# A change to a kernel

A Trainium2 kernel in Tile for eight cores. Each change is traced through the code before it is run; then its result is given, and at the end why.

## The inputs

From the reference program:

~~~python
kernel_name = 'mk_seq_postln_d1_jaxref_r8_cc7ee3'
~~~

The reference program's inputs, by name, type and shape, before any split over the cores:

~~~text
L0_attn_x: bfloat16 [4, 1024, 128]
L0_attn_Wq: bfloat16 [128, 128]
L0_attn_bq: bfloat16 [128]
L0_attn_Wk: bfloat16 [128, 128]
L0_attn_bk: bfloat16 [128]
L0_attn_Wv: bfloat16 [128, 128]
L0_attn_bv: bfloat16 [128]
L0_attn_Wo: bfloat16 [128, 128]
L0_attn_bo: bfloat16 [128]
L0_attn_phase_modulators: bfloat16 [16, 16]
L0_attn_interference_weights: bfloat16 [16]
L0_ffn_router_w: bfloat16 [128, 9]
L0_ffn_router_b: bfloat16 [9]
L0_ffn_w1: bfloat16 [8, 128, 512]
L0_ffn_w2: bfloat16 [8, 512, 128]
~~~

## The kernel

This version passes the check below. Parts that the changes do not touch are left out, as marked.

~~~python
import math
import ml_dtypes
import numpy as np
from concourse import bass, mybir
N_CORES = 8
H, W, D = 16, 16, 8
E_DIM = 128
SEQ, QN = 1024, 512
KT = SEQ // 128
QC = QN // 128
J = 3
NE, F = 8, 512
EPS = 1e-5
LOG2E = 1.0 / math.log(2.0)
T_SCALE = LOG2E / math.sqrt(D) * 256.0
MAGIC = 12582912.0
TWO_PI = 2.0 * math.pi
TWO_PI_HI = 6.28125
PI_HI = 3.140625
KERR = 2.7e-18 * 1000000.0
LIMIT = (100.0 * 256.0 / T_SCALE) ** 2
VS = 32 * H
BF = mybir.dt.bfloat16
# ... lines 24 to 27 left out
ALU = mybir.AluOpType
ACT = mybir.ActivationFunctionType
AX = mybir.AxisListType
NT = 2 * H
AHEAD, SKEW, POOL_END, ACT_END, LATE = 1, 4, 3, 2, 0.5
PA_BUFS, UD_BUFS, UP_BUFS, NZ_BUFS, NM_BUFS = 4, 6, 3, 12, 3
GROUPS = ((0, 8), (8, 16), (16, 24), (24, 28), (28, 30), (30, 31), (31, 32))
def grp(T):
    return next(g for g in GROUPS if g[0] <= T < g[1])
def n_chunks(g):
    return 2 if g[1] - g[0] == 8 else 4
def plan():
    STEP, DT, LAT = 0.265, 0.02, 0.25
# ... lines 41 to 48 left out
    bufs = dict(ACT=PA_BUFS, DVE=UD_BUFS, POOL=UP_BUFS)
    owner, sc_free, rel = {}, [0.0, 0.0], []
    score_n, evac_n, full_prev = 0, 0, False
    norm_q, rb_out, wo_q, wo_cnt = [], [], [], 0
    nz_free, nm_free = NZ_BUFS, NM_BUFS
    pre = dict(PE=[], ACT=[], DVE=[], POOL=[])
    for j in range(J):
        pre["DVE"].append((("vscale", j), 2.3, 4.5 * j, None, False))
    pre["ACT"].append((("touch",), 1.4, 0.0, ("evac", 0, 3), False))
    for k, n in enumerate((9, 10, 11, 0, 1, 2, 3, 4, 5, 6, 7, 8)):
        pre["PE"].append((("proj", n), 0.25, 6.0 + 1.1 * k, None, True))
        pre["ACT"].append((("hi", n), 0.5, 0.0, ("proj", n), False))
        if n < 9:
            pre["DVE"].append((("lo", n), 0.66, 0.0, ("hi", n), False))
        else:
            pre["PE"].append((("nrm", n), 0.15, 0.0, ("hi", n), False))
# ... lines 65 to 67 left out
    nz_done, zc_done, norm_n = 0, 0, 0
    t = 0.0
    def have(key, lat=LAT):
        return key in done and done[key] + lat <= t
    def load(g, dur):
        soon = sum(1.0 if done["tile", k] <= t + dur + 0.3 else LATE for k in queue[g])
        return KT * soon + (KT - cur[g][1] if cur[g] else 0)
    def oldest():
        return min(k[0] for k in chans + lin)
    def pick(on_act, dur):
# ... lines 78 to 87 left out
        T = k[0]
# ... lines 89 to 97 left out
    def release_t16(k):
        h = k[0] // 2
        if not any(c[0] // 2 == h for c in chans + lin):
            done["t16", h] = max(free.values())
    def run(eng, dur, op, key=None):
        ops.append((t, len(ops), op))
        free[eng] = t + dur
        if key:
            done[key] = t + dur
    while wo_cnt < NT:
# ... lines 108 to 110 left out
        for eng in pre:
            if free[eng] <= t and pre[eng]:
                key, dur, t0, dep, sc = pre[eng][0]
                if t >= t0 and (dep is None or have(dep)):
                    ok = [x for x in sc_free if x <= t] if sc else [0]
                    if ok:
# ... lines 117 to 122 left out
                        if eng == "PE":
                            full_prev = True
        if free["ACT"] <= t:
            h, c = divmod(evac_n, 4)
            if nz_done < NT and have(("pv", nz_done)) and nz_free and not any(pre.values()):
                nz_free -= 1
                run("ACT", 0.48, ("nz", nz_done), ("nz", nz_done))
                nz_done += 1
            elif evac_n < 4 * H and have(("score", h, c)):
                run("ACT", 0.905, ("evac", h, c), ("evac", h, c))
# ... lines 133 to 142 left out
        if free["DVE"] <= t:
# ... lines 144 to 147 left out
            elif rb_out and have(("rb", rb_out[0])) and nm_free:
                T = rb_out.pop(0)
# ... lines 150 to 163 left out
        if free["PE"] <= t:
            h, c = divmod(score_n, 4)
            sc_ok = [x for x in sc_free if x <= t]
            op = None
            if score_n < 4 * H and sc_ok and (h < 2 or have(("t16", h - 2))):
                sc_free.remove(sc_ok[0])
                run("PE", 0.64, ("score", h, c), ("score", h, c))
                score_n += 1
                full_prev = True
            elif zc_done < nz_done and have(("nz", zc_done)) and (zc_done not in [g[0] for g in GROUPS] or zc_done == 0
# ... lines 174 to 177 left out
            elif norm_q and sc_ok and have(("recip", grp(norm_q[0])[0])) and (
                    len(rb_out) == 0 and (t - done.get(("norm", norm_q[0] - 1), 0) > 5 or nz_free < 3 or score_n == 4 * H)):
                T = norm_q.pop(0)
# ... lines 181 to 184 left out
            elif wo_q and have(("norm", wo_q[0])):
                T = wo_q.pop(0)
# ... lines 187 to 190 left out
            else:
                mms = []
                for g in range(4):
# ... lines 194 to 199 left out
                    if cur[g]:
                        k, kt = cur[g]
                        T = k[0]
# ... lines 203 to 229 left out
    ident = np.eye(128, dtype=np.float32)
# ... lines 231 to 234 left out
    for par in range(2):
# ... lines 236 to 239 left out
    tab = np.concatenate([sel, blk, seliw.reshape(128, -1)], 1)
# ... lines 241 to 243 left out
def input_shard_spec():
    return {"L0_attn_x": (("core_a", "core_b"), None, None)}
def kernel(tc, ins, outs):
    nc = tc.nc
    scales, shifts, tab_np, masks_np, ident_np = _tables()
    x = ins["L0_attn_x"]
    out = outs[0]
    ident_d = nc.inline_tensor(ident_np.astype(ml_dtypes.bfloat16))
    tab_d = nc.inline_tensor(tab_np)
    mask_d = nc.inline_tensor(masks_np.astype(np.float32))
    identf_d = nc.inline_tensor(ident_np)
    def row(name):
        return ins[name][:].rearrange("(o n) -> o n", o=1)
    half = nc.sync.partition_id() % 2
    with tc.sbuf_pool(name="const", bufs=1) as cp, \
            tc.psum_pool(name="ps", bufs=1) as pp, \
            tc.sbuf_pool(name="scores", bufs=1) as tp16:
        wp_cm = tc.sbuf_pool(name="work", bufs=1)
        wp = wp_cm.__enter__()
        sp_cm = tc.sbuf_pool(name="setup", bufs=1)
        sp = sp_cm.__enter__()
        xk = sp.tile([128, KT, E_DIM], BF, name="xk")
        ident = sp.tile([128, 128], BF, name="ident")
        pmb = sp.tile([128, W * H], BF, name="pmb")
        wraw = sp.tile([128, 3, 128], BF, name="wraw")
        braw = sp.tile([1, 3, 128], BF, name="braw")
        mask = cp.tile([128, 2], F32, name="mask")
        tab = sp.tile([128, tab_np.shape[1]], BF, name="tab")
        identf = cp.tile([128, 128], F32, name="identf")
        iw16 = sp.tile([16, 1], BF, name="iw16")
        bo = cp.tile([1, 128], BF, name="bo")
        xq = cp.tile([128, QC, E_DIM], BF, name="xq")
        rw = cp.tile([128, NE + 1], BF, name="rw")
        rb = cp.tile([1, NE + 1], BF, name="rb")
        nc.sync.dma_start(out=xk[:].rearrange("p (u c) e -> p u (c e)", u=2), in_=x[0].rearrange("(u p c) e -> p u (c e)", u=2, p=128))
        nc.scalar.dma_start(out=pmb[:], in_=ins["L0_attn_phase_modulators"][:, :].rearrange("w h -> (w h)").partition_broadcast(128))
        nc.sync.dma_start(out=ident[:], in_=ident_d[:, :])
        nc.scalar.dma_start(out=wraw[:, 0, :], in_=ins["L0_attn_Wq"][:, :])
        nc.sync.dma_start(out=wraw[:, 1, :], in_=ins["L0_attn_Wk"][:, :])
        nc.sync.dma_start(out=braw[:, 0, :], in_=row("L0_attn_bq"))
        nc.sync.dma_start(out=braw[:, 1, :], in_=row("L0_attn_bk"))
        nc.sync.dma_start(out=mask[:], in_=mask_d[:, :])
        nc.sync.dma_start(out=wraw[:, 2, :], in_=ins["L0_attn_Wv"][:, :])
        nc.sync.dma_start(out=braw[:, 2, :], in_=row("L0_attn_bv"))
        nc.sync.dma_start(out=tab[:], in_=tab_d[:, :])
        nc.sync.dma_start(out=identf[:], in_=identf_d[:, :])
        nc.sync.dma_start(out=iw16[:], in_=ins["L0_attn_interference_weights"][:].rearrange("(n o) -> n o", o=1))
        nc.sync.dma_start(out=bo[:], in_=row("L0_attn_bo"))
        nc.sync.dma_start(out=xq[:], in_=x[0, bass.ds(half * QN, QN), :].rearrange("(p c) e -> p c e", p=128))
        nc.sync.dma_start(out=rw[:], in_=ins["L0_ffn_router_w"][:, :])
        nc.sync.dma_start(out=rb[:], in_=row("L0_ffn_router_b"))
        woe = cp.tile([128, H, 128], BF, name="woe")
        wo_v = ins["L0_attn_Wo"][:, :].rearrange("(h d) e -> d h e", d=D)
        ENGINES = {mybir.EngineType.PE, mybir.EngineType.Activation, mybir.EngineType.DVE, mybir.EngineType.Pool}
        scratch = sp.tile([128, 1], F32, name="scratch")
        sel = cp.tile([128, 248], F32R, name="sel")
        selb = cp.tile([128, 16, 128], F32R, name="selb")
        fill = cp.tile([1, 2, 128], BF, name="fill")
        ones = cp.tile([1, 128], BF, name="ones")
        wpad = sp.tile([128, 2, 16, 4, 8], BF, name="wpad")
        bpad = sp.tile([1, 2, 16, 4, 8], BF, name="bpad")
        vst = cp.tile([128, J * KT * VS + 16], BF, name="vst")
        c2 = sp.tile([128, W * H], F32, name="c2")
        kk = sp.tile([128, W * H], F32, name="kk")
        cexp = cp.tile([128, W * H], F32, name="cexp")
        cdve = cp.tile([128, W * H], F32, name="cdve")
        xkT = sp.tile([128, SEQ], BF, name="xkT")
        bcol = cp.tile([128, 10], F32, name="bcol")
        mbc = cp.tile([128, 8], F32, name="mbc")
        QT = [cp.tile([128, QN], BF, name=f"QT{i}") for i in range(4)]
        KTt = [cp.tile([128, SEQ], BF, name=f"KT{i}") for i in range(4)]
        projs, his, sqs = {}, {}, {}
        half_pe = nc.tensor.partition_id() % 2
        xq_cols = xkT[:, bass.ds(half_pe * QN, QN)]
        def vblk(j, k0, k1, lo, hi):
            return vst[:, 16 + (j * KT + k0) * VS:16 + (j * KT + k1) * VS].rearrange("p (a m) -> p a m", m=32)[:, :, lo:hi]
        def wblk(n, i):
            return wpad[:, n, 4 * i:4 * i + 4].rearrange("p g r d -> p (g r d)")
        def pad_heads(eng, dst, src, n, h0, h1):
            eng.tensor_copy(dst[:, n, h0:h1], src[:, n, D * h0:D * h1].rearrange("p (h d) -> p h d", d=D).unsqueeze(2).to_broadcast([src.shape[0], h1 - h0, 4, D]))
        def emit_proj(n):
            if n < 9:
                i, m, cc = n // 3 + 1, min(n % 3, 1), max(n % 3 - 1, 0)
                w_ = wblk(m, i)
            else:
                i, m, cc = 0, min(n - 9, 1), max(n - 10, 0)
                w_ = wraw[:, m, :]
            projs[n] = pp.tile([128, 512], F32, name="pj", tag="sc", bufs=2)
            nc.tensor.matmul(projs[n][:], lhsT=w_, rhs=xq_cols if m == 0 else xkT[:, 512 * cc:512 * cc + 512], start=True, stop=True)
        def split_hi(ps, m, i):
            hi_t = sp.tile([128, 512], BF, name="hi_t", bufs=2)
            nc.scalar.activation(hi_t[:], ps, ACT.Identity, bias=mbc[:, 4 * m + i:4 * m + i + 1], scale=mask[:, m:m + 1])
            return hi_t
        def split_lo(dst, ps, hi_t, m, i):
            nc.vector.scalar_tensor_tensor(dst, ps, bcol[:, 4 * m + i:4 * m + i + 1], hi_t[:], op0=ALU.add, op1=ALU.add)
        def emit_hi(n):
            if n < 9:
                i, m = n // 3 + 1, min(n % 3, 1)
                his[n] = split_hi(projs[n][:], m, i)
            else:
                m = min(n - 9, 1)
                sqs[n] = sp.tile([128, 512], BF, name="sq", bufs=2)
                nc.scalar.activation(sqs[n][:], projs[n][:], ACT.Square, bias=bcol[:, 8 + m:9 + m])
        def emit_lo(n):
            i, m, cc = n // 3 + 1, min(n % 3, 1), max(n % 3 - 1, 0)
            dst = QT[i][:] if m == 0 else KTt[i][:, 512 * cc:512 * cc + 512]
            split_lo(dst, projs[n][:], his[n], m, i)
        warm = cp.tile([128, 1024], BF, name="warm")
        def keep_busy(n, tag, bufs):
            ps = pp.tile([128, 512], F32, name="warmp", tag=tag, bufs=bufs)
            for _ in range(n):
                nc.tensor.matmul(ps[:], lhsT=warm[:, 0:128], rhs=warm[:, bass.ds(half_pe * QN, QN)], start=True, stop=True)
        with tc.manual_schedule(engines=ENGINES):
# ... lines 357 to 362 left out
            for j in range(J):
                nc.gpsimd.memset(vblk(j, 0, KT, 8, 9), scales[j])
            for n in range(2):
                pad_heads(nc.gpsimd, wpad, wraw, n, 4, 16)
            nc.gpsimd.tensor_copy(selb[:].rearrange("p v (s m) -> p (v s) m", m=16), ident[:].unsqueeze(2).to_broadcast([128, 128, 16]))
            nc.gpsimd.tensor_copy(sel[:], tab[:, 0:248])
            nc.gpsimd.memset(fill[:], 1.0)
            for n in range(2):
                nc.gpsimd.memset(fill[:, n, :].rearrange("p (c r) -> p c r", c=4)[:, :, 0:8 * n + 8], 0.0)
            nc.gpsimd.memset(woe[:], 0.0)
            nc.vector.memset(ones[:], 1.0)
            nc.vector.memset(scratch[:], 0.0)
            nc.scalar.activation(scratch[:], scratch[:], ACT.Sin)
            nc.vector.memset(vst[:, 0:12 * VS].rearrange("p (a m) -> p a m", m=32)[:, :, 0:16], 0.0)
            nc.vector.tensor_scalar(kk[:], pmb[:], 1.0 / math.pi, MAGIC, op0=ALU.mult, op1=ALU.add)
            nc.vector.tensor_scalar(kk[:], kk[:], MAGIC, None, op0=ALU.subtract)
            nc.vector.scalar_tensor_tensor(c2[:], kk[:], -PI_HI, pmb[:], op0=ALU.mult, op1=ALU.add)
            nc.vector.scalar_tensor_tensor(c2[:], kk[:], -(math.pi - PI_HI), c2[:], op0=ALU.mult, op1=ALU.add)
            nc.vector.tensor_scalar(c2[:], c2[:], 3.1415925, -3.1415925, op0=ALU.min, op1=ALU.max)
            for hv in range(2):
                tp = pp.tile([128, 512], BF, name="tp", tag="pv", bufs=2)
                for c in range(4):
                    nc.tensor.transpose(tp[:, 128 * c:128 * c + 128], xk[:, 4 * hv + c, :], ident[:])
                if hv == 1:
                    for n in range(2):
                        pad_heads(nc.vector, bpad, braw, n, 0, 16)
                (nc.scalar.copy if hv == 0 else nc.vector.tensor_copy)(xkT[:, 512 * hv:512 * hv + 512], tp[:])
            bps = pp.tile([128, 10], F32, name="bps", tag="wo", bufs=1)
            for n in range(2):
                for i in range(4):
                    nc.tensor.matmul(bps[:, 4 * n + i:4 * n + i + 1], lhsT=bpad[:, n, 4 * i:4 * i + 4].rearrange("p g r d -> p (g r d)"), rhs=ones[:, 0:1], start=True, stop=True)
                nc.tensor.matmul(bps[:, 8 + n:9 + n], lhsT=braw[:, n, :], rhs=ones[:, 0:1], start=True, stop=True)
            nc.vector.tensor_copy(bcol[:], bps[:])
            for n in range(2):
                nc.vector.tensor_scalar(mbc[:, 4 * n:4 * n + 4], bcol[:, 4 * n:4 * n + 4], mask[:, n:n + 1], None, op0=ALU.mult)
            nc.scalar.activation(c2[:], c2[:], ACT.Sin)
            blocks, vps = [], []
            for m, cc, tag, bufs in ((0, 0, "zc", 1), (1, 0, "pv", 2), (1, 1, "sc", 2)):
                ps = pp.tile([128, 512], F32, name="pj0", tag=tag, bufs=bufs)
                nc.tensor.matmul(ps[:], lhsT=wblk(m, 0), rhs=xkT[:, 512 * cc:512 * cc + 512] if m else xq_cols, start=True, stop=True)
                blocks.append((KTt[0][:, 512 * cc:512 * cc + 512] if m else QT[0][:], ps, split_hi(ps[:], m, 0), m))
            for hv in range(2):
                ps = pp.tile([128, 512], F32, name="pv0", tag="wo" if hv == 0 else "pv", bufs=1 + hv)
                for c in range(4):
                    kt = 4 * hv + c
                    nc.tensor.matmul(ps[:, 128 * c:128 * c + 128], lhsT=xkT[:, 128 * kt:128 * kt + 128], rhs=wraw[:, 2, :], start=True, stop=False)
                    nc.tensor.matmul(ps[:, 128 * c:128 * c + 128], lhsT=ones[:], rhs=braw[:, 2, :], start=False, stop=True)
                vps.append(ps)
            nc.vector.tensor_tensor(c2[:], c2[:], c2[:], op=ALU.mult)
            for dst, ps, hi_t, m in blocks:
                split_lo(dst, ps[:], hi_t, m, 0)
            nc.vector.tensor_scalar(cdve[:], c2[:], -0.5, 0.5, op0=ALU.mult, op1=ALU.add)
            nc.vector.tensor_scalar(cexp[:], c2[:], -math.log(2.0) / 256.0, math.log(2.0) / 256.0, op0=ALU.mult, op1=ALU.add)
        for s in range(8):
            nc.sync.dma_start(out=woe[16 * s:16 * s + 8, :, :], in_=wo_v)
            nc.sync.dma_start(out=woe[16 * s + 9:16 * s + 16, :, :], in_=wo_v[0:7])
        def emit_touch():
            nc.scalar.activation(scratch[:], scratch[:], ACT.Exp)
            keep_busy(12, "zc", 1)
        def emit_vscale(j):
            src = [vps[hv][:].rearrange("p (a d) -> p a d", d=D) for hv in range(2)]
            for hv in range(2):
                nc.vector.tensor_scalar(vblk(j, 4 * hv, 4 * hv + 4, 0, 8), src[hv], scales[j], None, op0=ALU.mult)
            for hv in range(2):
                nc.vector.scalar_tensor_tensor(vblk(j, 4 * hv, 4 * hv + 4, 9, 16), src[hv][:, :, 0:7], scales[j],
                                               vblk(j, 4 * hv, 4 * hv + 4, 0, 7), op0=ALU.mult, op1=ALU.subtract)
        iwc = cp.tile([128, 2], F32, name="iwc")
        flag = cp.tile([1, 1], I32, name="flag")
        chk = {}
        def emit_nrm(n):
            if n == 9:
                chk["np"] = pp.tile([128, KT + QC, H], F32, name="nps", tag="zc", bufs=1)
            for c in range(4):
                nc.tensor.matmul(chk["np"][:, 4 * (n - 9) + c, :], lhsT=sqs[n][:, 128 * c:128 * c + 128], rhs=tab[:, 248:264], start=True, stop=True)
        def emit_chk(k):
            if k == 0:
                chk["nm"] = sp.tile([128, 2, H], F32, name="nm")
                for n, (a, b) in enumerate(((0, QC), (QC, QC + KT))):
                    nc.vector.tensor_reduce(chk["nm"][:, n, :], chk["np"][:, a:b, :].rearrange("p c h -> p h c"), axis=AX.X, op=ALU.max)
            elif k == 1:
                chk["nmp"] = pp.tile([16, 2, 128], F32, name="nmp", tag="zc", bufs=1)
                for n in range(2):
                    nc.tensor.transpose(chk["nmp"][:, n, :], chk["nm"][:, n, :], identf[:])
            elif k == 2:
                nmx = sp.tile([16, 2], F32, name="nmx")
                chk["pr"] = sp.tile([16, 1], F32, name="nprod")
                nc.vector.tensor_reduce(nmx[:], chk["nmp"][:], axis=AX.X, op=ALU.max)
                nc.vector.tensor_tensor(chk["pr"][:], nmx[:, 0:1], nmx[:, 1:2], op=ALU.mult)
            elif k == 3:
                npt = pp.tile([128, 18], F32, name="npt", tag="zc", bufs=1)
                chk["pt"], chk["iw"] = npt[0:1, 0:16], npt[:, 16:18]
                nc.tensor.transpose(chk["pt"], chk["pr"][:], identf[0:16, 0:16])
                for par in range(2):
                    nc.tensor.matmul(chk["iw"][:, par:par + 1], lhsT=tab[0:16, 264 + 128 * par:392 + 128 * par], rhs=iw16[:], start=True, stop=True)
            else:
                nmax = sp.tile([1, 1], F32, name="nmax")
                nc.vector.tensor_reduce(nmax[:], chk["pt"], axis=AX.X, op=ALU.max)
                nc.vector.tensor_scalar(flag[:], nmax[:], LIMIT, None, op0=ALU.is_le)
                nc.vector.tensor_scalar(flag[:], flag[:], -1.0, 1.0, op0=ALU.mult, op1=ALU.add)
                nc.vector.tensor_copy(iwc[:], chk["iw"])
        t16s, scs, tiles, pvs, nzs, zcs, rs, rbps, nms = {}, {}, {}, {}, {}, {}, {}, {}, {}
        pools = {}
        def col_of(T, g, i):
            w, h = 4 * (2 * (T % 2) + i) + g, T // 2
            return slice(w * H + h, w * H + h + 1)
        def emit_score(h, c):
            i, g = h // 4, h % 4
            if c == 0:
                t16s[h] = tp16.tile([128, SEQ * QN // 128], I16, name="t16", bufs=2)
            ps = scs[h, c] = pp.tile([128, 1024], F32, name="sc", tag="sc", bufs=2)
            for b in range(2):
                kt = 2 * c + b
                nc.tensor.matmul(ps[:, 512 * b:512 * b + 512], lhsT=KTt[i][32 * g:32 * g + 24, 128 * kt:128 * kt + 128],
                                 rhs=QT[i][32 * g:32 * g + 24, :], start=True, stop=True)
        def emit_evac(h, c):
            nc.scalar.activation(t16s[h][:, 1024 * c:1024 * c + 1024], scs[h, c][:], ACT.Copy, scale=T_SCALE)
        def emit_act_exp(key):
            T, g, i, j = key
            tiles[key] = pt = wp.tile([128, SEQ * QN // 128], BF, name="pa", bufs=PA_BUFS)
            nc.scalar.activation(pt[:], t16s[T // 2][:], ACT.Exp, scale=cexp[:, col_of(T, g, i)])
        def emit_lin_exp(key, on_pool):
            T, g, i, j = key
            if on_pool:
                ut = wp.tile([128, SEQ * QN // 128], I16, name="up", bufs=UP_BUFS)
            else:
                ut = wp.tile([128, SEQ * QN // 128], I16, name="ud", bufs=UD_BUFS)
            tiles[key] = ut.bitcast(BF)
            (nc.gpsimd if on_pool else nc.vector).tensor_scalar(
                ut[:], t16s[T // 2][:], cdve[:, col_of(T, g, i)], 16256.0 + 128.0 * shifts[j], op0=ALU.mult, op1=ALU.add)
        def emit_pv(mms):
            for (T, g, i, j), kt, first, last in mms:
                if T not in pvs:
                    pvs[T] = pp.tile([128, QN], F32, name="pv", tag="pv", bufs=2)
                base = (j * KT + kt) * VS + 32 * (T // 2) + (16 if i == 0 else 0)
                nc.tensor.matmul(pvs[T][32 * g:32 * g + 32, :], lhsT=vst[:, base:base + 32],
                                 rhs=tiles[T, g, i, j][:, 512 * kt:512 * kt + 512], start=first, stop=last)
        def emit_nz(T):
            if T == 0:
                sp_cm.__exit__(None, None, None)
                pools["cm"] = tc.sbuf_pool(name="norm", bufs=1, reuse_waits="tile")
                pools["nz"] = pools["cm"].__enter__()
            nzs[T] = pools["nz"].tile([128, QN], F32R, name="nz", bufs=NZ_BUFS)
            nc.scalar.copy(nzs[T][:], pvs[T][:])
        def emit_zc(T):
            a, b = grp(T)
            n, nch = b - a, n_chunks((a, b))
            cw, rows = QN // nch, 128 // nch
            if T == a:
                zcs[a] = pp.tile([128, cw], F32, name="zc", tag="zc", bufs=1)
                if 8 * n < rows:
                    nc.tensor.matmul(zcs[a][:], lhsT=fill[:, n - 1, :], rhs=ones[:], start=True, stop=False)
            for c in range(nch):
                off = rows * c + 8 * (T - a)
                nc.tensor.matmul(zcs[a][:], lhsT=sel[:, 120 - off:248 - off], rhs=nzs[T][:, cw * c:cw * c + cw],
                                 start=(T == a and c == 0 and 8 * n == rows), stop=(T == b - 1 and c == nch - 1))
        def emit_recip(a):
            if a == GROUPS[-1][0]:
                keep_busy(4, "pv", 2)
            cw = QN // n_chunks(grp(a))
            rs[a] = pools["nz"].tile([128, cw], F32R, name="r", bufs=2)
            with nc.allow_low_precision(reason="float32r holds what the matmul reads"):
                nc.vector.reciprocal(rs[a][:], zcs[a][:])
        def emit_rb(T):
            a, b = grp(T)
            nch = n_chunks((a, b))
            cw, rows = QN // nch, 128 // nch
            rbps[T] = pp.tile([128, QN], F32, name="rbp", tag="sc", bufs=2)
            for c in range(nch):
                nc.tensor.matmul(rbps[T][:, cw * c:cw * c + cw], lhsT=selb[:, rows * c // 8 + T - a, :], rhs=rs[a][:], start=True, stop=True)
        def emit_norm(T):
            if T == NT - 1:
                keep_busy(3, "pv", 2)
            nms[T] = pools["nz"].tile([128, QN], BF, name="nm", bufs=NM_BUFS)
            nc.vector.scalar_tensor_tensor(nms[T][:], nzs[T][:].bitcast(F32), iwc[:, T % 2:T % 2 + 1], rbps[T][:], op0=ALU.mult, op1=ALU.mult)
        def emit_wo(T, last):
            if "wo" not in pools:
                pools["wo"] = pp.tile([128, QC, E_DIM], F32, name="wo", tag="wo", bufs=1)
                for c in range(QC):
                    nc.tensor.matmul(pools["wo"][:, c, :], lhsT=ones[:], rhs=bo[:], start=(c == 0), stop=False)
            wo = pools["wo"]
            for c in range(QC):
                nc.tensor.matmul(wo[:, c, :], lhsT=nms[T][:, 128 * c:128 * c + 128], rhs=woe[:, T // 2, :],
                                 start=False, stop=last and c == QC - 1)
        emitters = dict(score=emit_score, evac=emit_evac, aexp=emit_act_exp, lexp=emit_lin_exp, pv=emit_pv, nz=emit_nz,
                        zc=emit_zc, recip=emit_recip, rb=emit_rb, norm=emit_norm, wo=emit_wo,
                        touch=emit_touch, vscale=emit_vscale, proj=emit_proj, hi=emit_hi, lo=emit_lo, nrm=emit_nrm, chk=emit_chk)
        res = cp.tile([128, QC, E_DIM], F32, name="res")
# ... lines 550 to 552 left out
        w1 = tp16.tile([128, NE, F], BF, name="w1", tag="t16", bufs=2)
        w2 = tp16.tile([128, NE, 4, E_DIM], BF, name="w2", tag="t16", bufs=2)
        nc.sync.dma_start(out=w1[:], in_=ins["L0_ffn_w1"][:, :, :].rearrange("e d f -> d e f"))
        nc.sync.dma_start(out=w2[:], in_=ins["L0_ffn_w2"][:, :, :].rearrange("e (c p) d -> p e c d", p=128))
        for c in range(QC):
            nc.vector.tensor_tensor(res[:, c, :], xq[:, c, :], pools["wo"][:, c, :], op=ALU.add)
        pools["cm"].__exit__(None, None, None)
        wp_cm.__exit__(None, None, None)
        unsafe = nc.values_load(flag[:], min_val=0, max_val=1, skip_runtime_bounds_check_because="the flag is the result of a comparison")
        with tc.If(unsafe, preferred_fallthrough_block=False):
            with tc.sbuf_pool(name="redo", bufs=1) as fp:
                att = fp.tile([128, H, QC, D], F32, name="att")
                iwr = fp.tile([128, W], BF, name="iwr")
                iwf = fp.tile([128, W], F32, name="iwf")
                wof = fp.tile([128, E_DIM], BF, name="wof")
                bof = fp.tile([128, E_DIM], BF, name="bof")
# ... lines 569 to 578 left out
                with tc.For_i(0, H * QC, 1) as n:
                    qh = fp.tile([24, 128], BF, name="qh")
                    kh = fp.tile([24, SEQ], BF, name="kh")
                    nc.sync.dma_start(out=qh[:], in_=qd[bass.ds(n * 32, 24), :])
                    nc.sync.dma_start(out=kh[:], in_=kd[bass.ds((n // QC) * 32, 24), :])
                    acc = fp.tile([128, SEQ], F32, name="facc")
                    s0 = fp.tile([128, SEQ], F32, name="fs0")
                    sps = pp.tile([128, 1024], F32, name="fsc", tag="sc", bufs=2)
# ... lines 587 to 590 left out
                    with tc.For_i(0, W, 1) as w:
                        s_ = fp.tile([128, SEQ], F32, name="fs")
                        z_ = fp.tile([128, SEQ], F32, name="fz")
                        n_ = fp.tile([128, SEQ], F32, name="fn")
                        cw = fp.tile([128, 1], F32, name="fcw")
                        nmx_ = fp.tile([128, 1], F32, name="fm")
                        sm_ = fp.tile([128, 1], F32, name="fsum")
# ... lines 598 to 615 left out
                    op_ = pp.tile([128, D], F32, name="fo", tag="zc", bufs=1)
                    pt_ = fp.tile([128, SEQ], BF, name="fp")
                    for hv in range(2):
                        tps = pp.tile([128, 512], F32, name="ft", tag="pv", bufs=2)
# ... lines 620 to 626 left out
                tps = pp.tile([128, 512], F32, name="ft2", tag="pv", bufs=2)
                fat = fp.tile([128, 512], BF, name="fat")
                attc = fp.tile([128, QC, E_DIM], F32, name="attc")
# ... lines 630 to 633 left out
                rps = pp.tile([128, QC, E_DIM], F32, name="fr", tag="zc", bufs=1)
# ... lines 635 to 638 left out
        with tc.sbuf_pool(name="tail", bufs=1, reuse_waits="tile") as wp:
            st = wp.tile([128, 2, QC, 6], F32, name="st")
            mv = wp.tile([128, 2, QC, 2], F32, name="mv")
            std = wp.tile([128, 2, QC], F32, name="std")
            rstd = wp.tile([128, 2, QC], F32, name="rstd")
            mhalf = wp.tile([128, QC], F32, name="mhalf")
            epst = wp.tile([128, 1], F32, name="epst")
            dummy = wp.tile([1, 1], F32, name="dummy")
            x1 = wp.tile([128, QC, E_DIM], F32, name="x1")
            x1T = wp.tile([128, QN], BF, name="x1T")
            x1L = wp.tile([128, QN], BF, name="x1L")
            pr = wp.tile([128, QC, NE + 1], F32, name="pr")
            den = wp.tile([128, QC, NE + 1], F32, name="den")
            sm = wp.tile([128, QC], F32, name="sm")
            top = wp.tile([128, QC, 8], F32, name="top")
            lgs = wp.tile([128, QC, NE + 1], F32, name="lgs")
            rest = wp.tile([128, QC, NE + 1], F32, name="rest")
            gate = wp.tile([128, QC, NE + 1], F32, name="gate")
            gx = wp.tile([128, QC], F32, name="gx")
            acc = wp.tile([128, QC, E_DIM], F32, name="acc")
            mine = wp.tile([128, 2, 2 * E_DIM], BF, name="mine")
            every = wp.tile([128, 2, N_CORES, 2 * E_DIM], BF, name="every")
            hps, hts, yps = {}, {}, {}
            def layernorm(n, dst, src, c0, c1, on_pool=False):
                for c in range(c0, c1):
                    nc.vector.bn_stats(st[:, n, c, :], src[:, c, :])
# ... lines 665 to 672 left out
                for c in range(c0, c1):
                    nc.vector.tensor_scalar(dst(c), src[:, c, :], mv[:, n, c, 0:1], rstd[:, n, c:c + 1], op0=ALU.subtract, op1=ALU.mult)
            def touch(func):
                nc.scalar.activation(dummy[:], dummy[:], func)
            def transposes(v):
                tps = pp.tile([128, 256], F32, name="tpf", tag="pv", bufs=2)
                for c in range(2):
                    nc.tensor.transpose(tps[:, 128 * c:128 * c + 128], x1[:, 2 * v + c, :], identf[:])
                nc.scalar.copy(x1T[:, 256 * v:256 * v + 256], tps[:])
                nc.vector.tensor_tensor(x1L[:, 256 * v:256 * v + 256], tps[:], x1T[:, 256 * v:256 * v + 256], op=ALU.subtract)
            def ffn_up(v, e):
                hps[v, e] = pp.tile([128, 1024], F32, name="hp", tag="sc", bufs=2)
                for f in range(4):
                    nc.tensor.matmul(hps[v, e][:, 256 * f:256 * f + 256], lhsT=w1[:, e, 128 * f:128 * f + 128], rhs=x1T[:, 256 * v:256 * v + 256], start=True, stop=True)
            def ffn_gelu(v, e):
                hts[v, e] = wp.tile([128, 4, 256], BF, name="hT", bufs=4)
                nc.scalar.activation(hts[v, e][:].rearrange("p f n -> p (f n)"), hps[v, e][:], ACT.Gelu)
            def ffn_down(v, e):
                yps[v, e] = pp.tile([128, 2, E_DIM], F32, name="yp", tag=("pv", "pv", "wo")[e % 3], bufs=(2, 2, 1)[e % 3])
                for c in range(2):
                    for f in range(4):
                        nc.tensor.matmul(yps[v, e][:, c, :], lhsT=hts[v, e][:, f, 128 * c:128 * c + 128], rhs=w2[:, e, f, :], start=(f == 0), stop=(f == 3))
            def ffn_acc(v, e):
                for c in range(2 * v, 2 * v + 2):
                    nc.vector.scalar_tensor_tensor(acc[:, c, :], yps[v, e][:, c - 2 * v, :], gate[:, c, e:e + 1], acc[:, c, :], op0=ALU.mult, op1=ALU.add)
            def wide(t):
                return t.unsqueeze(2).to_broadcast([128, QC, NE + 1])
            with tc.manual_schedule(engines={mybir.EngineType.PE, mybir.EngineType.Activation, mybir.EngineType.DVE}):
# ... lines 701 to 704 left out
                lg = pp.tile([128, QC, NE + 1], F32, name="lg", tag="zc", bufs=1)
# ... lines 706 to 759 left out
~~~

## The check

Each version is built for the chip and then run in the instruction-level simulator with its race detector on. The run must end, and the outputs must be finite and agree with the reference within bounds. A version can fail by a data race, a semaphore race, a deadlock, NaN or inf, wrong values, a read of memory that it has not written, or a refusal by the build. The simulator fills memory that was never written with NaN and refuses most reads of bytes that still belong to an earlier tile. Tile gives a tile its slot at its first write; tiles of one tag take their slots in the order in which the code first writes them, while other ready work may be reordered; a deadlock over slots is found when the kernel is built. The race detector takes semaphore waits and drains, with what follows from them, as order. Queue order serves between TensorE's matmuls and transposes, except in the row-tile case below; on another engine it does not order a compute instruction's write after an earlier compute instruction's read, whatever the distance. It also counts as data races, when nothing orders them, two engines on one PSUM bank and 32-partition quadrant, reads included; two matmuls from different row tiles of one tiling mode into one bank and quadrant; and two Pool instructions in which different Q7 cores both read or both write the same 16 partitions, the cores being counted from each operand's start partition. A wait on an engine's compute instruction covers its earlier compute instructions. Most reads of SBUF or PSUM bytes last written under another tensor's name are refused, padding included.

## Change 1, to the kernel above

~~~diff
--- before.py
+++ after.py
@@ -54,9 +54,8 @@
     pre = dict(PE=[], ACT=[], DVE=[], POOL=[])
     for j in range(J):
         pre["DVE"].append((("vscale", j), 2.3, 4.5 * j, None, False))
-    pre["ACT"].append((("touch",), 1.4, 0.0, ("evac", 0, 3), False))
     for k, n in enumerate((9, 10, 11, 0, 1, 2, 3, 4, 5, 6, 7, 8)):
-        pre["PE"].append((("proj", n), 0.25, 6.0 + 1.1 * k, None, True))
+        pre["PE"].append((("proj", n), 0.25, 6.0 + 3.0 * k, None, True))
         pre["ACT"].append((("hi", n), 0.5, 0.0, ("proj", n), False))
         if n < 9:
             pre["DVE"].append((("lo", n), 0.66, 0.0, ("hi", n), False))
@@ -124,7 +123,7 @@
                             full_prev = True
         if free["ACT"] <= t:
             h, c = divmod(evac_n, 4)
-            if nz_done < NT and have(("pv", nz_done)) and nz_free and not any(pre.values()):
+            if nz_done < NT and have(("pv", nz_done)) and nz_free:
                 nz_free -= 1
                 run("ACT", 0.48, ("nz", nz_done), ("nz", nz_done))
                 nz_done += 1
@@ -165,7 +164,7 @@
             h, c = divmod(score_n, 4)
             sc_ok = [x for x in sc_free if x <= t]
             op = None
-            if score_n < 4 * H and sc_ok and (h < 2 or have(("t16", h - 2))):
+            if score_n < 4 * H and sc_ok and (h < 2 or have(("t16", h - 2))) and (h < 4 or have(("lo", 3 * (h // 4) - 1))):
                 sc_free.remove(sc_ok[0])
                 run("PE", 0.64, ("score", h, c), ("score", h, c))
                 score_n += 1
@@ -260,24 +259,37 @@
             tc.sbuf_pool(name="scores", bufs=1) as tp16:
         wp_cm = tc.sbuf_pool(name="work", bufs=1)
         wp = wp_cm.__enter__()
-        sp_cm = tc.sbuf_pool(name="setup", bufs=1)
-        sp = sp_cm.__enter__()
-        xk = sp.tile([128, KT, E_DIM], BF, name="xk")
-        ident = sp.tile([128, 128], BF, name="ident")
-        pmb = sp.tile([128, W * H], BF, name="pmb")
-        wraw = sp.tile([128, 3, 128], BF, name="wraw")
-        braw = sp.tile([1, 3, 128], BF, name="braw")
+        nz_cm = tc.sbuf_pool(name="norm", bufs=1)
+        nzp = nz_cm.__enter__()
+        def slot(name):
+            return nzp.tile([128, 1024], BF, name=name, tag="nz", bufs=NZ_BUFS)
+        xk = slot("xk")[:].rearrange("p (c e) -> p c e", c=KT)
+        bpad = slot("bpad")[0:1, :].rearrange("p (n h r d) -> p n h r d", n=2, h=H, r=4)
+        raw = slot("raw")
+        braw = raw[0:1, 0:384].rearrange("p (n e) -> p n e", n=3)
+        iw16 = raw[0:16, 384:385]
+        pmb = raw[:, 512:768]
+        ident = raw[:, 768:896]
+        coef = slot("coef")
+        kk, c2 = coef[:, 0:512].bitcast(F32), coef[:, 512:1024].bitcast(F32)
+        xkT = slot("xkT")
+        wpad = slot("wpad")[:].rearrange("p (n h r d) -> p n h r d", n=2, h=H, r=4)
+        hi_ts = slot("hi_t")
+        sq_ts = slot("sq")
+        misc = slot("misc")
+        tab = misc[:, 0:520]
+        wraw = misc[:, 520:904].rearrange("p (n e) -> p n e", n=3)
+        scratch = misc[:, 904:906].bitcast(F32)
+        norms = slot("norms")[:].bitcast(F32)
         mask = cp.tile([128, 2], F32, name="mask")
-        tab = sp.tile([128, tab_np.shape[1]], BF, name="tab")
         identf = cp.tile([128, 128], F32, name="identf")
-        iw16 = sp.tile([16, 1], BF, name="iw16")
         bo = cp.tile([1, 128], BF, name="bo")
         xq = cp.tile([128, QC, E_DIM], BF, name="xq")
         rw = cp.tile([128, NE + 1], BF, name="rw")
         rb = cp.tile([1, NE + 1], BF, name="rb")
-        nc.sync.dma_start(out=xk[:].rearrange("p (u c) e -> p u (c e)", u=2), in_=x[0].rearrange("(u p c) e -> p u (c e)", u=2, p=128))
-        nc.scalar.dma_start(out=pmb[:], in_=ins["L0_attn_phase_modulators"][:, :].rearrange("w h -> (w h)").partition_broadcast(128))
-        nc.sync.dma_start(out=ident[:], in_=ident_d[:, :])
+        nc.sync.dma_start(out=xk.rearrange("p (u c) e -> p u (c e)", u=2), in_=x[0].rearrange("(u p c) e -> p u (c e)", u=2, p=128))
+        nc.scalar.dma_start(out=pmb, in_=ins["L0_attn_phase_modulators"][:, :].rearrange("w h -> (w h)").partition_broadcast(128))
+        nc.sync.dma_start(out=ident, in_=ident_d[:, :])
         nc.scalar.dma_start(out=wraw[:, 0, :], in_=ins["L0_attn_Wq"][:, :])
         nc.sync.dma_start(out=wraw[:, 1, :], in_=ins["L0_attn_Wk"][:, :])
         nc.sync.dma_start(out=braw[:, 0, :], in_=row("L0_attn_bq"))
@@ -285,9 +297,9 @@
         nc.sync.dma_start(out=mask[:], in_=mask_d[:, :])
         nc.sync.dma_start(out=wraw[:, 2, :], in_=ins["L0_attn_Wv"][:, :])
         nc.sync.dma_start(out=braw[:, 2, :], in_=row("L0_attn_bv"))
-        nc.sync.dma_start(out=tab[:], in_=tab_d[:, :])
+        nc.sync.dma_start(out=tab, in_=tab_d[:, :])
         nc.sync.dma_start(out=identf[:], in_=identf_d[:, :])
-        nc.sync.dma_start(out=iw16[:], in_=ins["L0_attn_interference_weights"][:].rearrange("(n o) -> n o", o=1))
+        nc.sync.dma_start(out=iw16, in_=ins["L0_attn_interference_weights"][:].rearrange("(n o) -> n o", o=1))
         nc.sync.dma_start(out=bo[:], in_=row("L0_attn_bo"))
         nc.sync.dma_start(out=xq[:], in_=x[0, bass.ds(half * QN, QN), :].rearrange("(p c) e -> p c e", p=128))
         nc.sync.dma_start(out=rw[:], in_=ins["L0_ffn_router_w"][:, :])
@@ -295,19 +307,14 @@
         woe = cp.tile([128, H, 128], BF, name="woe")
         wo_v = ins["L0_attn_Wo"][:, :].rearrange("(h d) e -> d h e", d=D)
         ENGINES = {mybir.EngineType.PE, mybir.EngineType.Activation, mybir.EngineType.DVE, mybir.EngineType.Pool}
-        scratch = sp.tile([128, 1], F32, name="scratch")
         sel = cp.tile([128, 248], F32R, name="sel")
         selb = cp.tile([128, 16, 128], F32R, name="selb")
         fill = cp.tile([1, 2, 128], BF, name="fill")
         ones = cp.tile([1, 128], BF, name="ones")
-        wpad = sp.tile([128, 2, 16, 4, 8], BF, name="wpad")
-        bpad = sp.tile([1, 2, 16, 4, 8], BF, name="bpad")
         vst = cp.tile([128, J * KT * VS + 16], BF, name="vst")
-        c2 = sp.tile([128, W * H], F32, name="c2")
-        kk = sp.tile([128, W * H], F32, name="kk")
         cexp = cp.tile([128, W * H], F32, name="cexp")
         cdve = cp.tile([128, W * H], F32, name="cdve")
-        xkT = sp.tile([128, SEQ], BF, name="xkT")
+        hi_n = [0]
         bcol = cp.tile([128, 10], F32, name="bcol")
         mbc = cp.tile([128, 8], F32, name="mbc")
         QT = [cp.tile([128, QN], BF, name=f"QT{i}") for i in range(4)]
@@ -331,19 +338,20 @@
             projs[n] = pp.tile([128, 512], F32, name="pj", tag="sc", bufs=2)
             nc.tensor.matmul(projs[n][:], lhsT=w_, rhs=xq_cols if m == 0 else xkT[:, 512 * cc:512 * cc + 512], start=True, stop=True)
         def split_hi(ps, m, i):
-            hi_t = sp.tile([128, 512], BF, name="hi_t", bufs=2)
-            nc.scalar.activation(hi_t[:], ps, ACT.Identity, bias=mbc[:, 4 * m + i:4 * m + i + 1], scale=mask[:, m:m + 1])
+            hi_t = hi_ts[:, 512 * (hi_n[0] % 2):512 * (hi_n[0] % 2) + 512]
+            hi_n[0] += 1
+            nc.scalar.activation(hi_t, ps, ACT.Identity, bias=mbc[:, 4 * m + i:4 * m + i + 1], scale=mask[:, m:m + 1])
             return hi_t
         def split_lo(dst, ps, hi_t, m, i):
-            nc.vector.scalar_tensor_tensor(dst, ps, bcol[:, 4 * m + i:4 * m + i + 1], hi_t[:], op0=ALU.add, op1=ALU.add)
+            nc.vector.scalar_tensor_tensor(dst, ps, bcol[:, 4 * m + i:4 * m + i + 1], hi_t, op0=ALU.add, op1=ALU.add)
         def emit_hi(n):
             if n < 9:
                 i, m = n // 3 + 1, min(n % 3, 1)
                 his[n] = split_hi(projs[n][:], m, i)
             else:
                 m = min(n - 9, 1)
-                sqs[n] = sp.tile([128, 512], BF, name="sq", bufs=2)
-                nc.scalar.activation(sqs[n][:], projs[n][:], ACT.Square, bias=bcol[:, 8 + m:9 + m])
+                sqs[n] = sq_ts[:, 512 * (n % 2):512 * (n % 2) + 512]
+                nc.scalar.activation(sqs[n], projs[n][:], ACT.Square, bias=bcol[:, 8 + m:9 + m])
         def emit_lo(n):
             i, m, cc = n // 3 + 1, min(n % 3, 1), max(n % 3 - 1, 0)
             dst = QT[i][:] if m == 0 else KTt[i][:, 512 * cc:512 * cc + 512]
@@ -364,25 +372,25 @@
                 nc.gpsimd.memset(vblk(j, 0, KT, 8, 9), scales[j])
             for n in range(2):
                 pad_heads(nc.gpsimd, wpad, wraw, n, 4, 16)
-            nc.gpsimd.tensor_copy(selb[:].rearrange("p v (s m) -> p (v s) m", m=16), ident[:].unsqueeze(2).to_broadcast([128, 128, 16]))
+            nc.gpsimd.tensor_copy(selb[:].rearrange("p v (s m) -> p (v s) m", m=16), ident.unsqueeze(2).to_broadcast([128, 128, 16]))
             nc.gpsimd.tensor_copy(sel[:], tab[:, 0:248])
             nc.gpsimd.memset(fill[:], 1.0)
             for n in range(2):
                 nc.gpsimd.memset(fill[:, n, :].rearrange("p (c r) -> p c r", c=4)[:, :, 0:8 * n + 8], 0.0)
             nc.gpsimd.memset(woe[:], 0.0)
             nc.vector.memset(ones[:], 1.0)
-            nc.vector.memset(scratch[:], 0.0)
-            nc.scalar.activation(scratch[:], scratch[:], ACT.Sin)
+            nc.vector.memset(scratch, 0.0)
+            nc.scalar.activation(scratch, scratch, ACT.Sin)
             nc.vector.memset(vst[:, 0:12 * VS].rearrange("p (a m) -> p a m", m=32)[:, :, 0:16], 0.0)
-            nc.vector.tensor_scalar(kk[:], pmb[:], 1.0 / math.pi, MAGIC, op0=ALU.mult, op1=ALU.add)
-            nc.vector.tensor_scalar(kk[:], kk[:], MAGIC, None, op0=ALU.subtract)
-            nc.vector.scalar_tensor_tensor(c2[:], kk[:], -PI_HI, pmb[:], op0=ALU.mult, op1=ALU.add)
-            nc.vector.scalar_tensor_tensor(c2[:], kk[:], -(math.pi - PI_HI), c2[:], op0=ALU.mult, op1=ALU.add)
-            nc.vector.tensor_scalar(c2[:], c2[:], 3.1415925, -3.1415925, op0=ALU.min, op1=ALU.max)
+            nc.vector.tensor_scalar(kk, pmb, 1.0 / math.pi, MAGIC, op0=ALU.mult, op1=ALU.add)
+            nc.vector.tensor_scalar(kk, kk, MAGIC, None, op0=ALU.subtract)
+            nc.vector.scalar_tensor_tensor(c2, kk, -PI_HI, pmb, op0=ALU.mult, op1=ALU.add)
+            nc.vector.scalar_tensor_tensor(c2, kk, -(math.pi - PI_HI), c2, op0=ALU.mult, op1=ALU.add)
+            nc.vector.tensor_scalar(c2, c2, 3.1415925, -3.1415925, op0=ALU.min, op1=ALU.max)
             for hv in range(2):
                 tp = pp.tile([128, 512], BF, name="tp", tag="pv", bufs=2)
                 for c in range(4):
-                    nc.tensor.transpose(tp[:, 128 * c:128 * c + 128], xk[:, 4 * hv + c, :], ident[:])
+                    nc.tensor.transpose(tp[:, 128 * c:128 * c + 128], xk[:, 4 * hv + c, :], ident)
                 if hv == 1:
                     for n in range(2):
                         pad_heads(nc.vector, bpad, braw, n, 0, 16)
@@ -395,7 +403,7 @@
             nc.vector.tensor_copy(bcol[:], bps[:])
             for n in range(2):
                 nc.vector.tensor_scalar(mbc[:, 4 * n:4 * n + 4], bcol[:, 4 * n:4 * n + 4], mask[:, n:n + 1], None, op0=ALU.mult)
-            nc.scalar.activation(c2[:], c2[:], ACT.Sin)
+            nc.scalar.activation(c2, c2, ACT.Sin)
             blocks, vps = [], []
             for m, cc, tag, bufs in ((0, 0, "zc", 1), (1, 0, "pv", 2), (1, 1, "sc", 2)):
                 ps = pp.tile([128, 512], F32, name="pj0", tag=tag, bufs=bufs)
@@ -408,17 +416,14 @@
                     nc.tensor.matmul(ps[:, 128 * c:128 * c + 128], lhsT=xkT[:, 128 * kt:128 * kt + 128], rhs=wraw[:, 2, :], start=True, stop=False)
                     nc.tensor.matmul(ps[:, 128 * c:128 * c + 128], lhsT=ones[:], rhs=braw[:, 2, :], start=False, stop=True)
                 vps.append(ps)
-            nc.vector.tensor_tensor(c2[:], c2[:], c2[:], op=ALU.mult)
+            nc.vector.tensor_tensor(c2, c2, c2, op=ALU.mult)
             for dst, ps, hi_t, m in blocks:
                 split_lo(dst, ps[:], hi_t, m, 0)
-            nc.vector.tensor_scalar(cdve[:], c2[:], -0.5, 0.5, op0=ALU.mult, op1=ALU.add)
-            nc.vector.tensor_scalar(cexp[:], c2[:], -math.log(2.0) / 256.0, math.log(2.0) / 256.0, op0=ALU.mult, op1=ALU.add)
+            nc.vector.tensor_scalar(cdve[:], c2, -0.5, 0.5, op0=ALU.mult, op1=ALU.add)
+            nc.vector.tensor_scalar(cexp[:], c2, -math.log(2.0) / 256.0, math.log(2.0) / 256.0, op0=ALU.mult, op1=ALU.add)
         for s in range(8):
             nc.sync.dma_start(out=woe[16 * s:16 * s + 8, :, :], in_=wo_v)
             nc.sync.dma_start(out=woe[16 * s + 9:16 * s + 16, :, :], in_=wo_v[0:7])
-        def emit_touch():
-            nc.scalar.activation(scratch[:], scratch[:], ACT.Exp)
-            keep_busy(12, "zc", 1)
         def emit_vscale(j):
             src = [vps[hv][:].rearrange("p (a d) -> p a d", d=D) for hv in range(2)]
             for hv in range(2):
@@ -436,7 +441,7 @@
                 nc.tensor.matmul(chk["np"][:, 4 * (n - 9) + c, :], lhsT=sqs[n][:, 128 * c:128 * c + 128], rhs=tab[:, 248:264], start=True, stop=True)
         def emit_chk(k):
             if k == 0:
-                chk["nm"] = sp.tile([128, 2, H], F32, name="nm")
+                chk["nm"] = norms[:, 0:32].rearrange("p (n h) -> p n h", n=2)
                 for n, (a, b) in enumerate(((0, QC), (QC, QC + KT))):
                     nc.vector.tensor_reduce(chk["nm"][:, n, :], chk["np"][:, a:b, :].rearrange("p c h -> p h c"), axis=AX.X, op=ALU.max)
             elif k == 1:
@@ -444,20 +449,20 @@
                 for n in range(2):
                     nc.tensor.transpose(chk["nmp"][:, n, :], chk["nm"][:, n, :], identf[:])
             elif k == 2:
-                nmx = sp.tile([16, 2], F32, name="nmx")
-                chk["pr"] = sp.tile([16, 1], F32, name="nprod")
-                nc.vector.tensor_reduce(nmx[:], chk["nmp"][:], axis=AX.X, op=ALU.max)
-                nc.vector.tensor_tensor(chk["pr"][:], nmx[:, 0:1], nmx[:, 1:2], op=ALU.mult)
+                nmx = norms[0:16, 32:34]
+                chk["pr"] = norms[0:16, 34:35]
+                nc.vector.tensor_reduce(nmx, chk["nmp"][:], axis=AX.X, op=ALU.max)
+                nc.vector.tensor_tensor(chk["pr"], nmx[:, 0:1], nmx[:, 1:2], op=ALU.mult)
             elif k == 3:
                 npt = pp.tile([128, 18], F32, name="npt", tag="zc", bufs=1)
                 chk["pt"], chk["iw"] = npt[0:1, 0:16], npt[:, 16:18]
-                nc.tensor.transpose(chk["pt"], chk["pr"][:], identf[0:16, 0:16])
+                nc.tensor.transpose(chk["pt"], chk["pr"], identf[0:16, 0:16])
                 for par in range(2):
-                    nc.tensor.matmul(chk["iw"][:, par:par + 1], lhsT=tab[0:16, 264 + 128 * par:392 + 128 * par], rhs=iw16[:], start=True, stop=True)
+                    nc.tensor.matmul(chk["iw"][:, par:par + 1], lhsT=tab[0:16, 264 + 128 * par:392 + 128 * par], rhs=iw16, start=True, stop=True)
             else:
-                nmax = sp.tile([1, 1], F32, name="nmax")
-                nc.vector.tensor_reduce(nmax[:], chk["pt"], axis=AX.X, op=ALU.max)
-                nc.vector.tensor_scalar(flag[:], nmax[:], LIMIT, None, op0=ALU.is_le)
+                nmax = norms[0:1, 35:36]
+                nc.vector.tensor_reduce(nmax, chk["pt"], axis=AX.X, op=ALU.max)
+                nc.vector.tensor_scalar(flag[:], nmax, LIMIT, None, op0=ALU.is_le)
                 nc.vector.tensor_scalar(flag[:], flag[:], -1.0, 1.0, op0=ALU.mult, op1=ALU.add)
                 nc.vector.tensor_copy(iwc[:], chk["iw"])
         t16s, scs, tiles, pvs, nzs, zcs, rs, rbps, nms = {}, {}, {}, {}, {}, {}, {}, {}, {}
@@ -467,6 +472,8 @@
             return slice(w * H + h, w * H + h + 1)
         def emit_score(h, c):
             i, g = h // 4, h % 4
+            if (h, c) == (1, 0):
+                keep_busy(8, "zc", 1)
             if c == 0:
                 t16s[h] = tp16.tile([128, SEQ * QN // 128], I16, name="t16", bufs=2)
             ps = scs[h, c] = pp.tile([128, 1024], F32, name="sc", tag="sc", bufs=2)
@@ -497,11 +504,7 @@
                 nc.tensor.matmul(pvs[T][32 * g:32 * g + 32, :], lhsT=vst[:, base:base + 32],
                                  rhs=tiles[T, g, i, j][:, 512 * kt:512 * kt + 512], start=first, stop=last)
         def emit_nz(T):
-            if T == 0:
-                sp_cm.__exit__(None, None, None)
-                pools["cm"] = tc.sbuf_pool(name="norm", bufs=1, reuse_waits="tile")
-                pools["nz"] = pools["cm"].__enter__()
-            nzs[T] = pools["nz"].tile([128, QN], F32R, name="nz", bufs=NZ_BUFS)
+            nzs[T] = nzp.tile([128, QN], F32R, name="nz", bufs=NZ_BUFS)
             nc.scalar.copy(nzs[T][:], pvs[T][:])
         def emit_zc(T):
             a, b = grp(T)
@@ -519,7 +522,7 @@
             if a == GROUPS[-1][0]:
                 keep_busy(4, "pv", 2)
             cw = QN // n_chunks(grp(a))
-            rs[a] = pools["nz"].tile([128, cw], F32R, name="r", bufs=2)
+            rs[a] = nzp.tile([128, cw], F32R, name="r", bufs=2)
             with nc.allow_low_precision(reason="float32r holds what the matmul reads"):
                 nc.vector.reciprocal(rs[a][:], zcs[a][:])
         def emit_rb(T):
@@ -532,7 +535,7 @@
         def emit_norm(T):
             if T == NT - 1:
                 keep_busy(3, "pv", 2)
-            nms[T] = pools["nz"].tile([128, QN], BF, name="nm", bufs=NM_BUFS)
+            nms[T] = nzp.tile([128, QN], BF, name="nm", bufs=NM_BUFS)
             nc.vector.scalar_tensor_tensor(nms[T][:], nzs[T][:].bitcast(F32), iwc[:, T % 2:T % 2 + 1], rbps[T][:], op0=ALU.mult, op1=ALU.mult)
         def emit_wo(T, last):
             if "wo" not in pools:
@@ -545,7 +548,7 @@
                                  start=False, stop=last and c == QC - 1)
         emitters = dict(score=emit_score, evac=emit_evac, aexp=emit_act_exp, lexp=emit_lin_exp, pv=emit_pv, nz=emit_nz,
                         zc=emit_zc, recip=emit_recip, rb=emit_rb, norm=emit_norm, wo=emit_wo,
-                        touch=emit_touch, vscale=emit_vscale, proj=emit_proj, hi=emit_hi, lo=emit_lo, nrm=emit_nrm, chk=emit_chk)
+                        vscale=emit_vscale, proj=emit_proj, hi=emit_hi, lo=emit_lo, nrm=emit_nrm, chk=emit_chk)
         res = cp.tile([128, QC, E_DIM], F32, name="res")
         with tc.manual_schedule(engines=ENGINES):
             for op in plan():
@@ -556,7 +559,7 @@
         nc.sync.dma_start(out=w2[:], in_=ins["L0_ffn_w2"][:, :, :].rearrange("e (c p) d -> p e c d", p=128))
         for c in range(QC):
             nc.vector.tensor_tensor(res[:, c, :], xq[:, c, :], pools["wo"][:, c, :], op=ALU.add)
-        pools["cm"].__exit__(None, None, None)
+        nz_cm.__exit__(None, None, None)
         wp_cm.__exit__(None, None, None)
         unsafe = nc.values_load(flag[:], min_val=0, max_val=1, skip_runtime_bounds_check_because="the flag is the result of a comparison")
         with tc.If(unsafe, preferred_fallthrough_block=False):
~~~

### Trace

1. Hunks in order.
   - `plan()`: the `touch` op goes, projections are spaced 3.0 instead of 1.1, `nz` loses `not any(pre.values())`, and scores with h >= 4 wait for `lo`.
   - Pools: `setup` goes. `norm` opens early, and ten `slot(...)` tiles of [128, 1024] bf16 (2048 bytes) share tag `nz` with 12 bufs.
   - Views: xk, bpad, braw, iw16, pmb, ident, kk/c2, tab, wraw, scratch and norms become slices of those slots.
   - `split_hi`: two `hi_t` tiles become halves of `hi_ts`, chosen by `hi_n[0] % 2`. `sq` becomes halves chosen by `n % 2`.
   - `emit_touch` goes; `keep_busy(8, "zc", 1)` moves into `emit_score` at (1, 0).
   - `emit_chk` uses slices of `norms`. `emit_nz`, `emit_recip` and `emit_norm` use `nzp`, and the closing line exits `nz_cm`.

2. Do the views fit and align?
   - `raw`: braw 0:384, iw16 384:385, pmb 512:768, ident 768:896, all disjoint.
   - `misc`: tab 0:520 (248 + 16 + 256 columns, from the slices at 248, 264 and 392 + 128), wraw 520:904, scratch 904:906.
   - Scratch starts at byte 1808, a multiple of 4, so its fp32 view meets the Trainium skill's SBUF rule that an operand starts at a multiple of its element size.
   - wpad is 2·16·4·8 = 1024 elements, and kk and c2 are 256 fp32 each. The shapes agree.

3. Who writes the bytes first? xk, pmb, ident, wraw, braw, tab and iw16 have their DMAs, scratch its memset, and kk/c2 their Vector ops. bpad is filled by `pad_heads`, and norms 0:32, 32:34, 34:35 and 35:36 are written in chk 0, 2 and 4 before their reads. Part of the wpad fill for heads 0 to 3 lies in left-out lines. No printed view reads unwritten bytes.

4. Space and pool order. `norm` holds 12·2048 + 2·1024 + 3·1024 = 29696 bytes. It stood on top of `work` before, and the setup tiles were smaller than it, so the peak does not grow. `nz_cm` exits before `wp_cm`, in stack order.

5. Can `nz` tiles starve? Ten slots of 12 hold setup data. nz 0 and nz 1 can take the other two; the slots of xk, bpad and coef come free once setup has read them. Five are therefore available while the rest of the setup lives. One T needs up to 4·2·3 = 24 exponent tiles of 4096 elements, so about two T's could finish before the last projection, due from 39.0. Five slots cover that, and the slot ring shows no cycle.

6. Tag `zc` has one buffer. `keep_busy` at score (1, 0) comes after two score buffers have cycled a few times at 0.905 per evacuation, near 4, before projection 9 is due at 6.0; nps is not yet open. With the guard gone, zc(0) might come between nrm 9 and chk 4, where one open tile could block another. This depends on where the left-out lines 65 to 67 put the `chk` entries, and on the left-out end of the `zc` condition. The point stays open and no verdict rests on it.

7. `hi_ts` in setup. The first loop makes three blocks and calls `split_hi` for each before any `split_lo`.
   - Block 0 (Q): `hi_n` = 0, half 0:512.
   - Block 1 (K, cc = 0): `hi_n` = 1, half 512:1024.
   - Block 2 (K, cc = 1): `hi_n` = 2, 2 % 2 = 0, half 0:512 again.

   Only afterwards comes `for dst, ps, hi_t, m in blocks: split_lo(dst, ps[:], hi_t, m, 0)`. Does anything keep block 0's data until then?

8. Before the change, block 2's `hi_t` was a new tile, so its slot had to be released by block 0's `split_lo` before the ACTIVATE could write. Each tile had its own identity, and the later read counted as an accessor of the old tile. Now there is one tile and plain slices. Tile keeps the traced order of accesses: write by block 0, write by block 2, then the read by block 0's `split_lo`. That read is ordered after block 2's write. No race is reported, and the data is block 2's.

9. The effect. `split_lo` gives `(ps + bcol) + hi_t`, where `hi_t` is `mask * ps + mbc` and mbc is bcol times the same mask. The hi term belongs to the same projection, so that masked rows hold a remainder. For QT[0] the hi term now comes from K columns 512 to 1023. Wherever K's mask is nonzero, QT[0] holds Q plus a masked K value. The mask values are in the left-out `_tables`, but an all-zero mask would leave `hi_t` without a purpose. Block 1 (half 1) and block 2 (half 0, last writer) stay right.

10. Reach of the fault. QT[0] feeds scores for h = 0 to 3, in rows 32g to 32g + 24. The wrong rows enter every dot product of these four heads with whole Q and K magnitudes rather than rounding remainders. The softmax weights of 4 of 16 heads shift, and `nz`, `wo`, the layernorms and the router follow. The flag is computed from projections 9 to 11, so it does not see the fault and does not call the redo branch for it. Values stay finite: K is of ordinary size.

11. Later halves. Setup leaves `hi_n` at 3, and the plan spaces projections 3.0 apart while hi takes 0.5 and lo 0.66. hi(n + 2) is then normally traced after lo(n); if not, the same overwrite would repeat. For `sq`, 9, 10 and 11 take halves 1, 0 and 1. nrm(9) reads half 1 about 6 before hi(11) writes it, and traced order covers the reuse.

12. Removed `emit_touch`: it only warmed Exp on scratch and kept TensorE busy. The Trainium skill says the compiler back end puts a table load before every activation that needs one, so Exp still gets its table.

13. Weighing: the overwrite of block 0's hi half follows from fixed traced code, whatever the schedule. The `zc` question would stop the build earlier, but depends on unprinted lines. The forecast is a completed run with finite but wrong outputs, from heads 0 to 3.

Verdict before the run: it gives wrong values (chance of passing: 5 in 100).

### Result

The version deadlocked.

~~~text
concourse.bass_interp.DeadlockException: Deadlock detected!
Tile nmp_673 (needed by I-674, InstMatmult from kernel.py::450) is waiting for a slot of tag 'zc' of pool 'ps' (bufs=1); all of that tag's slots are held by zc_660.
Tile up_735 (needed by I-736, InstTensorScalarPtr from kernel.py::497) is waiting for a slot of tag 'up' (without tag= or offset=, a tile's tag is its name) of pool 'work' (bufs=3); all of that tag's slots are held by up_586, up_634, up_682.
If the tiles on a line above must be live at the same time, raise bufs= for their tag or give some of them another tag.
Core 0, ins I-675, InstMatmult from kernel.py::450 deadlocked waiting for instruction I-674, InstMatmult from kernel.py::450 to start in instruction I-675
Core 0, ins I-677, InstMatmult from kernel.py::339 deadlocked waiting for instruction I-675, InstMatmult from kernel.py::450 to start in instruction I-677
Core 0, ins I-680, InstMatmult from kernel.py::504 deadlocked waiting for instruction I-677, InstMatmult from kernel.py::339 to start in instruction I-680
Core 0, ins I-681, InstMatmult from kernel.py::504 deadlocked waiting for instruction I-680, InstMatmult from kernel.py::504 to start in instruction I-681
Core 0, ins I-684, InstMatmult from kernel.py::504 deadlocked waiting for instruction I-680, InstMatmult from kernel.py::504 to start in instruction I-684
Core 0, ins I-686, InstMatmult from kernel.py::504 deadlocked waiting for instruction I-684, InstMatmult from kernels/tile_own_2
~~~

## Trying a fix

Step 6 left this point open. `nmp_673`, needed by I-674 (line 450, the `chk` 1 transpose), wants the one `zc` buffer, held by `zc_660`, the accumulator of `emit_zc`. That tile is read only by `recip`, after all eight T's of its group, whose matmuls stand behind I-674 in TensorE's order. I-675, the projection I-677 and the PV matmuls I-680 to I-684 queue up, so `up_586`, `up_634` and `up_682` stay held and `up_735` waits. The message is cut at I-686. The trigger is dropping `not any(pre.values())` from `nz`, which had also kept `zc` behind the checks. The repair puts it on `zc` alone, so early `nz` stays. Steps 7 to 9 found a second fault: block 2 overwrites block 0's `hi_ts` half; it needs a third area.

~~~diff
--- before.py
+++ after.py
@@ -170,5 +170,5 @@
                 score_n += 1
                 full_prev = True
-            elif zc_done < nz_done and have(("nz", zc_done)) and (zc_done not in [g[0] for g in GROUPS] or zc_done == 0
+            elif zc_done < nz_done and not any(pre.values()) and have(("nz", zc_done)) and (zc_done not in [g[0] for g in GROUPS] or zc_done == 0
                                                                  or have(("recip", [g[0] for g in GROUPS if g[1] == zc_done][0]))):
                 run("PE", 0.3 if n_chunks(grp(zc_done)) == 2 else 0.6, ("zc", zc_done), ("zc", zc_done))
@@ -339,5 +339,5 @@
             nc.tensor.matmul(projs[n][:], lhsT=w_, rhs=xq_cols if m == 0 else xkT[:, 512 * cc:512 * cc + 512], start=True, stop=True)
         def split_hi(ps, m, i):
-            hi_t = hi_ts[:, 512 * (hi_n[0] % 2):512 * (hi_n[0] % 2) + 512]
+            hi_t = (sq_ts if hi_n[0] == 2 else hi_ts)[:, 512 * (hi_n[0] % 2):512 * (hi_n[0] % 2) + 512]
             hi_n[0] += 1
             nc.scalar.activation(hi_t, ps, ACT.Identity, bias=mbc[:, 4 * m + i:4 * m + i + 1], scale=mask[:, m:m + 1])
~~~

`zc` now opens only after every `pre` entry, likely the `chk` ones too, has been traced. Block 2 borrows `sq_ts` half 0, which its `split_lo` reads before `hi` 10 rewrites it, and no tile is added. Later `hi_ts` halves are safe, since two `sc` buffers put projection n + 2 behind `lo` n. The risk is a backlog of `nz` tiles: five slots are available before setup ends, and about two or three should be needed. Unprinted lines may hide another fault. Chance of passing: 77 in 100.

The patched version passed the check.

The run confirms a guard on `zc`, with early `nz` kept; neither hunk was tested alone, so the `hi_ts` hunk is not proven, and the patched version was not run on a chip. `zc` also awaits the last `hi` and `lo`. That the `chk` steps stand in `pre` is a guess at left-out lines. "whose matmuls stand behind I-674" is false for T = 0, whose first one opened `zc_660`.

## Why change 1 failed

The rule comes from the message: one tag's slot passes on only after release, and TensorE's order is fixed. Before the change, if the `chk` steps stand in `pre`, the guard on `nz` let no group's accumulator open among the check tiles. The second fault has its own rule: overlapping slices of one tile share bytes, so a later traced write replaces data whose read is traced after it. Separate `hi_t` tiles had protected that read: block 2's tile had to wait for the slot of block 0's.

On a chip. The build stops while the instructions are being ordered, so no program exists and nothing reaches a chip.

The trace in hindsight. Step 6 asked the right question and then set it aside: "The point stays open and no verdict rests on it". Step 13 ranked the value fault above it, although a build stop comes first. The printed lines carried more weight than that: the deleted guard was the only printed condition that kept `nz(0)`, and so `zc(0)`, behind all setup work, and the visible `or zc_done == 0` names group 0 as a special case. Projection 11 is not due before 12.0, and `nmp` and `npt` come later still. The exact moment of `zc(0)` depends on lines left out, but a tile that must live through eight T's on a shared single slot made the danger plain. Step 5 examined the `nz` slots, not this one.

Steps 7 to 9 found a second fault that the code supports. Its effect was not run, because the build stopped. The patched version lacks it: `sq_ts if hi_n[0] == 2 else hi_ts` gives block 2 other bytes.

To carry over. When a planner guard that keeps setup before the main loop is removed, list the tags both phases use: on a one-slot PSUM tag, an accumulator held over many steps must not open while setup tiles of that tag are still to be written ahead of its remaining matmuls in TensorE's order.
